# A change to a kernel

A Trainium2 kernel in Tile. Each change is traced through the code before it is run; then its result is given, and at the end why.

## The inputs

From the reference program:

~~~python
kernel_name = 'mk_seq_preln_d2_jaxref_r8_53b847'
~~~

The reference program's inputs, by name, type and shape:

~~~text
L0_attn_x: float32 [4, 1024, 128]
L0_attn_W_kv: float32 [128, 32]
L0_attn_g_kv: float32 [32]
L0_attn_W_kdec: float32 [32, 128]
L0_attn_W_vdec: float32 [32, 128]
L0_attn_W_q: float32 [128, 64]
L0_attn_W_qdec: float32 [64, 128]
L0_attn_W_krope: float32 [128, 512]
L0_attn_W_qrope: float32 [64, 512]
L0_attn_W_o: float32 [128, 128]
L0_ffn_router_w: float32 [128, 8]
L0_ffn_router_b: float32 [8]
L0_ffn_w1: float32 [8, 128, 1024]
L0_ffn_w2: float32 [8, 512, 128]
L1_attn_Wqkv: float32 [384, 128]
L1_attn_bqkv: float32 [384]
L1_attn_Wout: float32 [128, 128]
L1_attn_bout: float32 [128]
L1_attn_Wgate: float32 [128, 128]
L1_attn_bgate: float32 [128]
L1_attn_pos_bias: float32 [38, 16]
L1_ffn_ln_gamma: float32 [128]
L1_ffn_ln_beta: float32 [128]
L1_ffn_abel_w: float32 [128, 128]
L1_ffn_abel_b: float32 [128]
L1_ffn_moe_gate_w: float32 [128, 8]
L1_ffn_moe_gate_b: float32 [8]
L1_ffn_ew1: float32 [8, 128, 256]
L1_ffn_eb1: float32 [8, 256]
L1_ffn_ew2: float32 [8, 256, 128]
L1_ffn_eb2: float32 [8, 128]
L1_ffn_gens: float32 [3, 128, 128]
L1_ffn_gc_w: float32 [256, 1]
L1_ffn_gc_b: float32 [1]
~~~

## The kernel

This version passes the check below. Parts that the changes do not touch are left out, as marked.

~~~python
import itertools
from contextlib import ExitStack
import numpy as np
import concourse.bass as bass
import concourse.tile as tile
from concourse import bass_isa, mybir
from concourse.masks import make_identity
from concourse._compat import with_exitstack
F32 = mybir.dt.float32
BF16 = mybir.dt.bfloat16
I32 = mybir.dt.int32
AF = mybir.ActivationFunctionType
# ... lines 13 to 15 left out
P = 128
B, T, D = 4, 1024, 128
NB = T // P
NT = B * NB
H = 16
NPAIR = H // 2
ROPE, HD = 32, 8
# ... lines 23 to 40 left out
DIST = P - 1 + WIN
HSLOT = 32
# ... lines 43 to 46 left out
NROT = 3
# ... lines 48 to 51 left out
def shape_constants():
# ... lines 53 to 61 left out
    return {
# ... lines 63 to 73 left out
        "c_ninth": (
            np.arange(P)[:, None] % (2 * HSLOT) == np.array([HD, HSLOT + HD])
        ).astype(np.float32),
        "c_even": (
            np.arange(P)[:, None] // HSLOT % 2 == np.arange(2)
# ... lines 79 to 83 left out
def fused_layers(ctx: ExitStack, tc: tile.TileContext, a: dict, out: bass.AP):
    nc = tc.nc
    ctx.enter_context(nc.allow_non_contiguous_dma(reason="small per-partition vectors"))
    const = ctx.enter_context(tc.tile_pool(name="const", bufs=1))
    small = ctx.enter_context(tc.tile_pool(name="small", bufs=3))
    def load(name, shape, src, eng=None):
        t = const.tile(shape, F32, tag=name, name=name)
        (eng or nc.sync).dma_start(out=t, in_=src)
        return t
    def row_bcast(name, src, n):
        return load(name, [P, n], src.partition_broadcast(P), nc.gpsimd)
# ... lines 95 to 121 left out
    for b in range(1, B):
# ... lines 123 to 128 left out
    b_gate = load("b_gate", [P, 1], a["L1_attn_bgate"].rearrange("(p o) -> p o", o=1))
    w_out = load("w_out", [P, D], a["L1_attn_WoutT"])
# ... lines 131 to 145 left out
    def layer_norm(src):
        stats = small.tile([P, NB, 6], F32, tag="ln_stats")
        mv = small.tile([P, NB, 2], F32, tag="ln_mv")
        for i in range(NB):
            nc.vector.bn_stats(stats[:, i, :], src[:, i, :])
        for i in range(NB):
            nc.vector.bn_aggr(mv[:, i, :], stats[:, i, :])
        rstd = small.tile([P, NB], F32, tag="ln_rstd")
        nc.scalar.activation(rstd, mv[:, :, 1], AF.Sqrt, bias=ln_eps)
        nc.vector.reciprocal(rstd, rstd)
        return mv, rstd
    def normalize(dst, src, mv, rstd, i):
        nc.vector.tensor_scalar(
            dst, src, mv[:, i, 0:1], rstd[:, i : i + 1], ALU.subtract, ALU.mult
        )
    def first_max(oh, l, eq):
        mx = small.tile([P, NB], F32, tag="fm_mx")
# ... lines 163 to 168 left out
        rank = small.tile([P, NB], F32, tag="fm_rank")
# ... lines 170 to 195 left out
    def route(t0, t1, room, ps_1, slack=1):
# ... lines 197 to 217 left out
        xnas, xnT = [room([P, 4, D]) for _ in range(slack)], room([P, 512])
# ... lines 219 to 222 left out
        for b in range(t0 // NB, t1 // NB):
            til = slice(b * NB, (b + 1) * NB)
            own = slice(b * NB - t0, (b + 1) * NB - t0)
            xb = x[:, til, :]
            mv, rstd = layer_norm(xb)
            yield
            for g in range(NB // 4):
                xna = xnas[g % slack]
                for q in range(4):
                    i = g * 4 + q
                    (nc.vector, nc.gpsimd)[q % 2].tensor_scalar(
                        xna[:, q, :], xb[:, i, :], mv[:, i, 0:1], rstd[:, i : i + 1],
                        ALU.subtract, ALU.mult,
                    )
                for _ in range(slack):
# ... lines 238 to 241 left out
                nc.scalar.copy(xnT, ps)
# ... lines 243 to 248 left out
                for _ in range(slack):
                    yield
                ps = ps_1.tile([P, 512], F32, tag="ps1")
                for q in range(4):
                    nc.tensor.matmul(
                        ps[:, q * E : (q + 1) * E], xnT[:, q * P : (q + 1) * P], router_w,
# ... lines 255 to 263 left out
            nc.vector.tensor_tensor(
                lg, lg, mx.unsqueeze(2).to_broadcast([P, NB, E]), ALU.subtract
# ... lines 266 to 270 left out
            for _ in range(slack - 1):
                yield
        ps = ps_1.tile([P, 512], F32, tag="ps1")
# ... lines 274 to 280 left out
        before = room([P, E])
# ... lines 282 to 284 left out
        nc.vector.tensor_tensor(count, upto[:, :, nt - 1], before, ALU.subtract)
        nc.vector.tensor_tensor(uptof, uptof, total, ALU.subtract)
# ... lines 287 to 299 left out
        nc.vector.tensor_tensor(shift, ends, blocks, ALU.subtract)
        nc.vector.scalar_tensor_tensor(
            shift, shift, float(P), before, ALU.mult, ALU.subtract
# ... lines 303 to 341 left out
        for g in range(nt // 4):
# ... lines 343 to 347 left out
            for _ in range(slack):
                yield
        ps = ps_1.tile([P, 512], F32, tag="ps1")
        src = ps[:, : 2 * nblk]
        for t in range(nt):
            nc.tensor.matmul(
                src, inslot[:, t, :], idblk[:, t, :, :].rearrange("p j k -> p (j k)"),
# ... lines 355 to 357 left out
        nc.vector.tensor_copy(srcs, src.rearrange("p (j k) -> p j k", j=2))
# ... lines 359 to 364 left out
    keep = ph0.enter_context(tc.tile_pool(name="keep", bufs=1))
    with ExitStack() as ph:
        pc = ph.enter_context(tc.tile_pool(name="a_c", bufs=1))
        pk = ph.enter_context(tc.tile_pool(name="a_k", bufs=2))
        pw = ph.enter_context(tc.tile_pool(name="a_w", bufs=2))
        ps_v = ph.enter_context(tc.tile_pool(name="a_ps_v", bufs=1, space=PSUM))
        ps_1 = ph.enter_context(tc.tile_pool(name="a_ps_1", bufs=7, space=PSUM))
        ph.enter_context(tc.manual_schedule(engines={mybir.EngineType.PE}))
# ... lines 373 to 395 left out
        def heads_T(dst, nat, g, copy):
# ... lines 397 to 404 left out
            copy(dst[:, g * 4 : g * 4 + 4, :], ps.rearrange("p (q t) -> p q t", t=P))
        norms = {}
        def latents(n):
            b, c = divmod(n, 2)
            xb = x[:, b * NB : (b + 1) * NB, :]
            xns = []
            for q in range(4):
                xn = pw.tile([P, D], F32, tag="xn_nat", bufs=4)
                normalize(xn, xb[:, c * 4 + q, :], *norms[b], c * 4 + q)
                xns.append(xn)
            yield
            xnT = pw.tile([P, 512], F32, tag="xnT", bufs=1)
            ps = ps_1.tile([P, 512], F32, tag="ps1")
            for q in range(4):
                nc.tensor.transpose(ps[:, q * P : (q + 1) * P], xns[q], ident)
            nc.scalar.copy(xnT, ps)
            yield
            ps = ps_1.tile([P, 512], F32, tag="ps1")
            for q in range(4):
                nc.tensor.matmul(
                    ps[:, q * LAT : (q + 1) * LAT], xnT[:, q * P : (q + 1) * P], w_lat,
# ... lines 426 to 432 left out
            rms = small.tile([P, 4], F32, tag="rms")
            nc.vector.tensor_reduce(rms, sq, AX.X, ALU.add)
            nc.scalar.activation(rms, rms, AF.Sqrt, bias=rms_eps, scale=1.0 / KVR)
# ... lines 436 to 445 left out
            latent[n] = xnT, cT
            yield
        latent = {}
        def operands():
            norms[0] = layer_norm(x[:, :NB, :])
            coming = latents(0)
            next(coming)
            for _ in coming:
                yield
            for n in range(B * T // 512):
# ... lines 456 to 461 left out
                qT = (pk if n % 3 else keep).tile(
                    [P, NPAIR, 512], F32, tag="qT", bufs=2 if n % 3 else 1, name="qT"
                )
                xnT, cT = latent.pop(n)
                coming = latents(n + 1) if n + 1 < B * T // 512 else iter(())
                for q in range(4):
                    i = c * 4 + q
                    tok = slice(i * P, (i + 1) * P)
                    of = slice(q * P, (q + 1) * P)
                    if q == 2 and c == 1 and b + 1 < B:
                        norms[b + 1] = layer_norm(x[:, (b + 1) * NB : (b + 2) * NB, :])
                    if q == 3:
                        next(coming, None)
# ... lines 475 to 477 left out
                    nc.tensor.matmul(psk, xnT[:, of], w_krope, start=True, stop=True)
# ... lines 479 to 493 left out
                    ahead = q == 3 and n + 1 < B * T // 512
                    if ahead:
                        next(coming)
                        yield
                    for g in range(2):
                        heads_T(kT[:, :, tok], kn, g, nc.scalar.copy)
                        yield
                    if ahead:
                        next(coming)
                        yield
                    for g in range(2):
                        heads_T(qT[:, :, of], qn, g, (nc.vector.tensor_copy, nc.scalar.copy)[g])
                        if q == 3 and g == 1:
                            ready.append((b, c, kT, va, qT))
                        yield
                    if ahead:
                        next(coming)
                        yield
        def maxima(b, c, kT, va, qT):
            mxs = small.tile([P, 4, 2, H], F32, tag="mxs", bufs=2)
            def turn(m):
# ... lines 515 to 517 left out
                mT = small.tile([H, 512], F32, tag="mT", bufs=2)
                nc.scalar.copy(mT, ps[:H])
                for hh in range(2):
                    r = hh * SLOT + DQK
                    nc.sync.dma_start(
                        out=qT[r : r + 1, :, :], in_=mT[hh * NPAIR : (hh + 1) * NPAIR, :]
                    )
            def over():
                m = small.tile([P, 4, H], F32, tag="m", bufs=2)
# ... lines 527 to 533 left out
            for q in range(4):
                wide = (c * 4 + q + 1) * P
                for pr in range(NPAIR):
                    for k0 in range(0, wide, 512):
# ... lines 538 to 540 left out
                        for hh in range(2):
                            r0 = hh * SLOT
                            sc = ps_1.tile([P, 512], F32, tag="ps1")
                            nc.tensor.matmul(
                                sc[:, :n],
                                qT[r0 : r0 + SLOT, pr, q * P : (q + 1) * P],
# ... lines 547 to 567 left out
        def attend(b, c, kT, va, qT):
            on = pw.tile([P, 4, D], F32, tag="on", bufs=1)
            def normalized(avs, g):
# ... lines 571 to 576 left out
                rden = small.tile([P, 4, 4], F32, tag="rden")
# ... lines 578 to 608 left out
            for g in range(4):
                av = ps_v.tile([P, 512], F32, tag="av")
                for kb in order:
# ... lines 612 to 614 left out
                    def values(g=g, kb=kb, q0=q0, pts=pts, av=av):
                        for hl in range(4):
                            h = 4 * g + hl
                            nc.tensor.matmul(
                                av[hl * VSLOT : (hl + 1) * VSLOT, q0:],
                                va[:, kb, h * VW : h * VW + VSLOT],
                                pts[hl // 2][:, hl % 2, q0:],
# ... lines 622 to 628 left out
                    for pr in (2 * g, 2 * g + 1):
                        sts = []
                        for hh in range(2):
                            r0 = hh * SLOT
                            st = ps_1.tile([P, 512], F32, tag="ps1")
                            nc.tensor.matmul(
                                st[:, q0:],
                                kT[r0 : r0 + SLOT, pr, kb * P : (kb + 1) * P],
                                qT[r0 : r0 + SLOT, pr, q0:],
# ... lines 638 to 641 left out
                        for hh in range(2):
                            nc.scalar.activation(
                                pt[:, hh, q0:], sts[hh][:, q0:], AF.Exp, scale=ATT_SCALE
# ... lines 645 to 663 left out
        def exponential():
# ... lines 665 to 668 left out
            norm = small.tile([P, NROT], F32, tag="x_norm", bufs=1)
            nc.vector.tensor_reduce(norm, gens, AX.X, ALU.add, apply_absolute_value=True)
            nc.gpsimd.partition_all_reduce(norm, norm, P, bass_isa.ReduceOp.max)
            over = small.tile([P, NROT, EXPM_STEPS], F32, tag="x_over", bufs=1)
            for n in range(NROT):
                nc.vector.tensor_scalar(over[:, n, :], pow2, norm[:, n : n + 1], None, ALU.is_lt)
            over_i = small.tile([P, NROT, EXPM_STEPS], I32, tag="x_over_i", bufs=1)
            nc.vector.tensor_copy(over_i, over)
            nc.vector.tensor_scalar(over, over, -0.5, 1.0, ALU.mult, ALU.add)
            scale = small.tile([P, NROT], F32, tag="x_scale", bufs=1)
            nc.vector.tensor_reduce(scale, over, AX.X, ALU.mult)
            am, at, R, RT = [
                pw.tile([P, 2, 512], F32, tag="pt", bufs=4, name="pt")[:, 0, : NROT * P]
                .rearrange("p (n d) -> p n d", d=P) for _ in range(4)
            ]
            ident3 = ident.unsqueeze(1).to_broadcast(mat)
            nc.gpsimd.tensor_tensor(
                am, gens, scale.unsqueeze(2).to_broadcast(mat), ALU.mult
# ... lines 687 to 722 left out
        halves = B * T // 512
        chunks = 3 + 4 * 7
        items = (4 * NPAIR, 8 * NPAIR)
        making = operands()
        taking = (None for n in range(halves) for _ in maxima(*ready[n]))
        made = taken = 0
        def make(upto):
            nonlocal made
            while made < min(int(upto + 1e-6), halves * chunks):
                next(making)
                made += 1
        def take(upto):
            nonlocal taken
            while taken < min(int(upto + 1e-6), B * sum(items)):
                next(taking)
# ... lines 738 to 740 left out
        for k in range(first + items[0]):
# ... lines 742 to 747 left out
            if k % 2 == 0 or k > first + items[0] - 4:
                next(exping, None)
        for _ in exping:
# ... lines 751 to 756 left out
        routing = iter(())
        def start_routing():
            rooms = (
                pk.tile([P, NPAIR, 512], F32, tag="qT", bufs=2, name="qT"),
# ... lines 761 to 766 left out
        for n in range(halves):
# ... lines 768 to 782 left out
            for k, w in enumerate(weights):
# ... lines 784 to 786 left out
                following = next(steps)
# ... lines 788 to 790 left out
                next(routing, None)
# ... lines 792 to 798 left out
                if k == 1 and n == halves - 1:
                    w2 = keep.tile([P, E, NFC * D], F32, tag="qT", name="w2")
# ... lines 801 to 806 left out
        for _ in routing:
# ... lines 808 to 810 left out
    late = ctx.enter_context(
        tc.tile_pool(name="late", bufs=1, side="right", reuse_waits="tile")
# ... lines 813 to 819 left out
    with ph0 as ph:
        one = ph.enter_context(tc.tile_pool(name="f_1", bufs=1, reuse_waits="tile"))
        pw = ph.enter_context(tc.tile_pool(name="f_p", bufs=2, reuse_waits="tile"))
        ps_h = ph.enter_context(tc.tile_pool(name="f_ps_h", bufs=2, space=PSUM, reuse_waits="tile"))
        ps_t = ph.enter_context(tc.tile_pool(name="f_ps_t", bufs=1, space=PSUM, reuse_waits="tile"))
        ps_1 = ph.enter_context(tc.tile_pool(name="f_ps_1", bufs=2, space=PSUM, reuse_waits="tile"))
        ps_y = ph.enter_context(tc.tile_pool(name="f_ps_y", bufs=1, space=PSUM, reuse_waits="tile"))
        ph.enter_context(tc.manual_schedule(
            engines={mybir.EngineType.PE, mybir.EngineType.DVE, mybir.EngineType.Pool}
# ... lines 829 to 833 left out
        def fetch(j):
            (_, src_i, _, xn_d, _, _), k = of_group(j)
# ... lines 836 to 845 left out
        def front(j):
            (_, _, ex_i, _, _, _), k = of_group(j)
# ... lines 848 to 864 left out
        def back(j, hw, e):
            (_, _, _, _, y_d, _), k = of_group(j)
# ... lines 867 to 886 left out
        def tables():
# ... lines 888 to 893 left out
            for _ in range(3):
# ... lines 895 to 897 left out
            bias = one.tile([H, DIST], F32, tag="bias")
            nc.vector.tensor_copy(bias, ps[:H, :DIST])
            rev = one.tile([H, DIST], F32, tag="rev")
            nc.vector.tensor_copy(rev, bias[:, ::-1])
            bias_d = tc.dram_tile([2, H, DIST], F32, name="bias_d")
            nc.sync.dma_start(out=bias_d[0], in_=rev)
            nc.sync.dma_start(out=bias_d[1], in_=bias)
            yield
            w_qk = oc.tile([P, 2, H, HSLOT], F32, tag="w_qk")
# ... lines 907 to 914 left out
            for j in range(3):
                for hl in range(4)[slice(0, 4) if j == 0 else slice(j - 1, 4, 2)]:
                    nc.sync.dma_start(
                        out=b_qk[hl * HSLOT : hl * HSLOT + HD, j, :], in_=bq[min(j, 1), hl]
# ... lines 919 to 947 left out
            for dst, j in ((by_query, 1), (by_key, 0)):
                for h in range(H):
                    row = bias_d[j, h]
                    nc.sync.dma_start(
                        out=dst[:, h, :],
# ... lines 953 to 984 left out
                    x[:, t, :], yg[:, i, :], mp[:, t : t + 1], x[:, t, :], ALU.mult, ALU.add
                )
                if i % 2 == 1:
                    yield
        room = one.tile([P, 3584], F32, tag="room")
        aside = [route(*SORTED[1], Room(room), ps_1, slack=2), tables()]
        def piece():
            while aside:
                try:
                    next(aside[0])
                    return
                except StopIteration:
                    aside.pop(0)
        backs = {}
        first = routed[0][0]
        total = first + SORTED[1][1] - SORTED[1][0] + E - 1
        ahead = 5
        for j in range(ahead):
            fetch(j)
        turn(0)
        for j in range(total + 2):
            if j + ahead == first:
                while len(routed) < 2:
                    piece()
            if j + ahead < total:
                fetch(j + ahead)
            if j < total:
                backs[j] = back(j, *front(j))
            if j + 1 < total:
                turn(j + 1)
            piece()
            if j - 1 in backs:
                next(backs[j - 1])
            piece()
            if j - 2 in backs:
                next(backs.pop(j - 2))
            if j - 2 == first:
                for b in range(B - 2):
                    aside.append(outputs(b, pw.tile([P, NB, D], F32, tag="yg", name="yg")))
                aside.insert(-1, statistics())
# ... lines 1025 to 1031 stand in the diff
        xb = x[:, b * NB : (b + 1) * NB, :]
        def stats_of(src):
            stats = small.tile([P, NB, 6], F32, tag="ln_stats")
            mv = small.tile([P, NB, 2], F32, tag="ln_mv")
            for i in range(NB):
                nc.vector.bn_stats(stats[:, i, :], src[:, i, :])
                if i % 4 == 3:
                    yield
            for i in range(NB):
                nc.vector.bn_aggr(mv[:, i, :], stats[:, i, :])
            rstd = small.tile([P, NB], F32, tag="ln_rstd")
# ... lines 1043 to 1050 stand in the diff
            )
        mv, rstd = yield from stats_of(xb)
        for i in range(NB):
            normalized(xl[:, i, :], xb[:, i, :], mv, rstd, i)
        yield
        mv, rstd = yield from stats_of(xl)
        nc.gpsimd.tensor_tensor(xb, xb, xl, ALU.add)
        for g in range(NB // 4):
            xn = [xn_of() for q in range(4)]
            for q in range(4):
                normalized(xn[q], xl[:, g * 4 + q, :], mv, rstd, g * 4 + q)
            yield
            ps = ps_1.tile([P, 512], F32, tag="ps1")
            for q in range(4):
                nc.tensor.transpose(ps[:, q * P : (q + 1) * P], xn[q], ident)
            nc.vector.tensor_scalar(
                xnT[:, g * 512 : (g + 1) * 512], ps, gamma, beta, ALU.mult, ALU.add
            )
        yield
        ps = ps_1.tile([P, 512], F32, tag="ps1")
        for i in range(NB):
            nc.tensor.matmul(
                ps[:, i * E : (i + 1) * E], xnT[:, i * P : (i + 1) * P], mgate_w,
                start=True, stop=True,
            )
        lg = row()
        nc.vector.tensor_tensor(
            lg, ps[:, : NB * E].rearrange("p (i e) -> p i e", e=E),
            mgate_b.unsqueeze(1).to_broadcast([P, NB, E]), ALU.add,
        )
        yield
        oh1 = row()
        m1 = first_max(oh1, lg, row())
        yield
        nc.vector.scalar_tensor_tensor(lg, oh1, -3e38, lg, ALU.mult, ALU.add)
        oh2 = row()
        m2 = first_max(oh2, lg, row())
        e2 = small.tile([P, NB], F32, tag="e2")
        nc.vector.tensor_tensor(e2, m2, m1, ALU.subtract)
        nc.scalar.activation(e2, e2, AF.Exp)
        yield
        p1 = small.tile([P, NB], F32, tag="p1")
        nc.vector.tensor_scalar(p1, e2, 1.0, None, ALU.add)
        nc.vector.reciprocal(p1, p1)
        nc.vector.tensor_tensor(e2, e2, p1, ALU.mult)
        wt = row()
        nc.vector.tensor_tensor(
            wt, oh1, p1.unsqueeze(2).to_broadcast([P, NB, E]), ALU.mult
        )
        nc.vector.tensor_tensor(
            oh2, oh2, e2.unsqueeze(2).to_broadcast([P, NB, E]), ALU.mult
        )
        nc.vector.tensor_tensor(wt, wt, oh2, ALU.add)
        yield
        wTs = []
        for c in range(T // 512):
            ps = ps_1.tile([P, 512], F32, tag="ps1")
            for q in range(4):
                nc.tensor.transpose(
                    ps[:E, q * P : (q + 1) * P], wt[:, c * 4 + q, :], ident
                )
            wT = wT_of()
            nc.scalar.copy(wT, ps[:E])
            w_d = tc.dram_tile([E, 512], F32, name=f"wt_d{b}{c}")
            nc.sync.dma_start(out=w_d[:, :], in_=wT)
            wTs.append(w_d)
            yield
        prepared[b] = xnT, wTs
    with ph1 as ph:
        pk = ph.enter_context(tc.tile_pool(name="o_k", bufs=2, reuse_waits="tile"))
        pw = ph.enter_context(tc.tile_pool(name="o_p", bufs=2, reuse_waits="tile"))
        ps_v = ph.enter_context(tc.tile_pool(name="o_ps_v", bufs=1, space=PSUM, reuse_waits="tile"))
        ps_s = ph.enter_context(tc.tile_pool(name="o_ps_s", bufs=2, space=PSUM, reuse_waits="tile"))
        ps_1 = ph.enter_context(tc.tile_pool(name="o_ps_1", bufs=3, space=PSUM, reuse_waits="tile"))
        av = ps_v.tile([P, 512], F32, tag="av")
        zero = pw.tile([P, P], F32, tag="zero", bufs=1)
        nc.gpsimd.memset(zero, 0.0)
        due = []
        def later(steps, do):
            due.append([steps, do])
        def pass_step():
            for item in list(due):
                item[0] -= 1
# ... lines 1134 to 1142 stand in the diff
            va = pk.tile([P, NB, VCOLS], F32, tag="va")
            on = pk.tile([P, NB, D], F32, tag="on")
            of[b] = xnT, gT, va, on
            nc.gpsimd.memset(va, 1.0)
            q_d = tc.dram_tile([T, D], F32, name=f"q_d{b}")
            k_d = tc.dram_tile([REACH + T, D], F32, name=f"k_d{b}")
            v_d = tc.dram_tile([REACH + T, D], F32, name=f"v_d{b}")
            rows[b] = q_d, k_d, v_d
            for d in (k_d, v_d):
                for r in range(0, REACH, P):
                    n = min(P, REACH - r)
# ... lines 1154 to 1167 stand in the diff
            nc.gpsimd.tensor_tensor(
                xb, xb, b_out.unsqueeze(1).to_broadcast([P, NB, D]), ALU.add
            )
            def of_tokens(c, j):
                ps = ps_1.tile([P, 512], F32, tag="ps1")
                for q in range(4):
                    nc.tensor.matmul(
                        ps[:, q * D : (q + 1) * D],
                        xnT[:, c * 512 + q * P : c * 512 + (q + 1) * P],
                        w_qkv[:, j * D : (j + 1) * D], start=True, stop=True,
                    )
                return ps.rearrange("p (q d) -> p q d", q=4)
            def store(d, c, tile):
                r = d.shape[0] - T + c * 512
                nc.sync.dma_start(
                    out=d[r : r + 512, :].rearrange("(q p) d -> p q d", p=P), in_=tile
                )
            for c in range(T // 512):
                for j in range(2):
                    ps = of_tokens(c, j)
                    stage = pw.tile([P, 4, D], F32, tag="stage")
                    bias = b_qkv[:, j * D : (j + 1) * D].unsqueeze(1).to_broadcast([P, 4, D])
                    if j == 0:
                        nc.vector.scalar_tensor_tensor(
                            stage, ps, L1_SCALE, bias, ALU.mult, ALU.add
                        )
                    else:
                        nc.vector.tensor_tensor(stage, ps, bias, ALU.add)
                    store((q_d, k_d)[j], c, stage)
                    yield
            for c in range(T // 512):
# ... lines 1199 to 1205 stand in the diff
                    "p q (h d) -> p q h d", d=VW
                )[:, :, :, :HD]
                nc.vector.tensor_tensor(
                    vac, ps.rearrange("p q (h d) -> p q h d", d=HD),
                    b_qkv[:, 2 * D :].rearrange("p (h d) -> p h d", d=HD).unsqueeze(1)
                    .to_broadcast([P, 4, H, HD]), ALU.add,
                )
                stage = pw.tile([P, 4, D], F32, tag="stage")
                nc.scalar.copy(stage.rearrange("p q (h d) -> p q h d", d=HD), vac)
                store(v_d, c, stage)
                yield
        def chunk_of_operands(n, c):
            b, g = units[n]
            xnT = of[b][0]
            qT, kT = made[n]
            tok = slice(c * 512, (c + 1) * 512)
            for j in range(2):
                ps = ps_1.tile([P, 512], F32, tag="ps1")
                nc.tensor.matmul(
                    ps, w_qk[:, j, 4 * g : 4 * g + 4, :].rearrange("p h s -> p (h s)"),
                    xnT[:, tok], start=True, stop=True,
                )
                if j == 0:
                    nc.scalar.activation(
                        qT[:, tok], ps, AF.Identity, bias=b_qk[:, 0, g : g + 1],
                        scale=L1_SCALE,
                    )
                else:
                    for pl in range(2):
                        nc.scalar.activation(
                            kT[:, pl, tok], ps, AF.Identity,
                            bias=b_qk[:, 1 + pl, g : g + 1], scale=even[:, pl : pl + 1],
                        )
# ... lines 1239 to 1245 stand in the diff
                pk.tile([P, T], F32, tag="qT", bufs=3, name="qT"),
                pk.tile([P, 2, T], F32, tag="kT", bufs=3, name="kT"),
# ... lines 1248 to 1256 stand in the diff
            shape = [P, NB, NFAR, 4]
            def __init__(self, n):
                self.b, self.g = units[n]
            def rows_of(self, d, tag):
                t = pw.tile([P, NB * NFAR, 4 * HD], F32, tag=tag, bufs=1, name=tag)
                for o, off in enumerate(FAR):
                    nc.sync.dma_start(
                        out=t.rearrange("p (i o) d -> p i o d", o=NFAR)[:, :, o, :],
                        in_=d[REACH - off : REACH - off + T, self.g * 32 : (self.g + 1) * 32]
                        .rearrange("(i p) d -> p i d", p=P),
                    )
                return t
            def load_keys(self):
                self.k = self.rows_of(rows[self.b][1], "far_k")
                self.q = pw.tile([P, NB, 4 * HD], F32, tag="far_q", bufs=1, name="far_q")
                nc.sync.dma_start(
                    out=self.q,
                    in_=rows[self.b][0][:, self.g * 32 : (self.g + 1) * 32].rearrange(
                        "(i p) d -> p i d", p=P
                    ),
                )
            def load_values(self):
                self.v = self.rows_of(rows[self.b][2], "far_v")
            def scores(self):
                prod = pw.tile([P, NB * NFAR, 4 * HD], F32, tag="far_prod", bufs=1, name="prod")
                nc.gpsimd.tensor_tensor(
                    prod.rearrange("p (i o) d -> p i o d", o=NFAR),
                    self.k.rearrange("p (i o) d -> p i o d", o=NFAR),
                    self.q.unsqueeze(2).to_broadcast([P, NB, NFAR, 4 * HD]), ALU.mult,
                )
                part = prod.rearrange("p r (h d) -> p r h d", d=HD)
                for n in (4, 2):
                    nc.gpsimd.tensor_tensor(
                        part[:, :, :, :n], part[:, :, :, :n], part[:, :, :, n : 2 * n], ALU.add
                    )
                self.s = pw.tile([P, NB * NFAR, 4], F32, tag="far_s", name="far_s")
                nc.gpsimd.tensor_tensor(self.s, part[:, :, :, 0], part[:, :, :, 1], ALU.add)
                nc.gpsimd.tensor_tensor(
                    self.s, self.s,
# ... lines 1296 to 1298 left out
            def maxima(self):
                self.m = small.tile([P, NB, 4], F32, tag="far_m", name="far_m")
# ... lines 1301 to 1303 left out
            def subtract(self, mxs):
                s = self.s.rearrange("p (i o) h -> p i o h", o=NFAR)
                nc.gpsimd.tensor_tensor(
                    s, s, mxs.rearrange("p l i -> p i l").unsqueeze(2).to_broadcast(self.shape),
                    ALU.subtract,
# ... lines 1309 to 1322 left out
                ):
                    t = pw.tile([P, NB, w], F32, tag=tag, name=tag)
                    nc.gpsimd.tensor_tensor(
                        part[:, :, :2], part[:, :, :2], part[:, :, 2:4], ALU.add
                    )
                    nc.gpsimd.tensor_tensor(t, part[:, :, 0], part[:, :, 1], ALU.add)
                    nc.gpsimd.tensor_tensor(t, t, part[:, :, 4], ALU.add)
                    self.sums.append(t)
        fars = {}
        maxs_of = {}
        def maxima(n):
            b, g = units[n]
            qT, kT = made[n]
            mxs = pw.tile([P, 4, NB], F32, tag="mxs")
            maxs_of[n] = mxs
            for i in range(NB):
                k0 = max(0, i * P - MAXO)
                w = (i + 1) * P - k0
                sc = ps_s.tile([P, 2, 512], F32, tag="st", name="sc")
                for pl in range(2):
                    for hh in range(2):
                        r0 = hh * 2 * HSLOT
                        nc.tensor.matmul(
                            sc[:, hh, pl * 256 : pl * 256 + w],
                            qT[r0 : r0 + 2 * HSLOT, i * P : (i + 1) * P],
                            kT[r0 : r0 + 2 * HSLOT, pl, k0 : k0 + w], start=True, stop=True,
                        )
                sm = pw.tile([P, 4, WIN], F32, tag="sm", bufs=1)
                nc.vector.tensor_tensor(
                    sm[:, :, :w], sc.rearrange("p h (l c) -> p (h l) c", l=2)[:, :, :w],
                    by_query[:, 4 * g : 4 * g + 4, :w][:, :, ::-1], ALU.add,
                )
                nc.vector.tensor_reduce(mxs[:, :, i], sm[:, :, :w], AX.X, ALU.max)
                yield
            def over():
                near = mxs.rearrange("p l i -> p i l")
                nc.vector.tensor_tensor(near, near, fars[n].m, ALU.max)
                later(1, turn)
            def turn():
                ps = ps_1.tile([P, 512], F32, tag="ps1")
# ... lines 1363 to 1374 stand in the diff
            qT, kT = made.pop(n)
            gT, va, on = of[b][1:]
            avs = {}
            def normalized(c):
                ps = ps_1.tile([P, 512], F32, tag="ps1")
                for q in range(4):
                    nc.tensor.transpose(
                        ps[:, q * P : (q + 1) * P], avs[c][:, q * P : (q + 1) * P], ident
                    )
                pv = ps.rearrange("p (q h s) -> p q h s", q=4, s=VSLOT)
                fv, fs = fars[n].sums
                rden = small.tile([P, 4, 4], F32, tag="rden")
                nc.vector.tensor_tensor(
                    rden, pv[:, :, :, HD], fs[:, c * 4 : c * 4 + 4, :], ALU.add
                )
                nc.vector.reciprocal(rden, rden)
                own = on[:, c * 4 : c * 4 + 4, g * 32 : (g + 1) * 32].rearrange(
                    "p q (h d) -> p q h d", d=HD
                )
                nc.vector.tensor_tensor(
                    own, pv[:, :, :, :HD],
                    fv[:, c * 4 : c * 4 + 4, :].rearrange("p q (h d) -> p q h d", d=HD), ALU.add,
                )
                nc.vector.tensor_tensor(
                    own, own, rden.unsqueeze(3).to_broadcast([P, 4, 4, HD]), ALU.mult
                )
                if g == 3:
                    later(1, lambda: turned(c))
            def turned(c):
                ps = ps_1.tile([P, 512], F32, tag="ps1")
                for q in range(4):
                    nc.tensor.transpose(
# ... lines 1407 to 1413 stand in the diff
                for q in range(4):
                    o = po[:, q * D : (q + 1) * D]
                    nc.tensor.matmul(
                        o, acc[:, q * P : (q + 1) * P], w_out, start=True, stop=True
                    )
                xt = x[:, b * NB + c * 4 : b * NB + c * 4 + 4, :]
                nc.vector.tensor_tensor(
                    xt, xt, po.rearrange("p (q d) -> p q d", d=D), ALU.add
                )
            for kb in range(NB):
                q0 = kb * P
                w = min(WIN, T - q0)
                st = ps_s.tile([P, 2, 512], F32, tag="st")
                for pl in range(2):
                    for hh in range(2):
                        r0 = hh * 2 * HSLOT
                        nc.tensor.matmul(
                            st[:, hh, pl * 256 : pl * 256 + w],
                            kT[r0 : r0 + 2 * HSLOT, pl, q0 : q0 + P],
                            qT[r0 : r0 + 2 * HSLOT, q0 : q0 + w],
                            start=True, stop=True,
                        )
                sb = pw.tile([P, 4, WIN], F32, tag="sb")
                nc.vector.tensor_tensor(
                    sb[:, :, :w], st.rearrange("p h (l c) -> p (h l) c", l=2)[:, :, :w],
                    by_key[:, 4 * g : 4 * g + 4, WIN - w :][:, :, ::-1], ALU.add,
                )
                pt = pw.tile([P, 4, WIN], F32, tag="pt")
                nc.scalar.activation(pt[:, :, :w], sb[:, :, :w], AF.Exp)
                def values(kb=kb, q0=q0, w=w, pt=pt):
                    cut = min(w, 512 - q0 % 512)
                    for lo, hi in ((0, cut), (cut, w)):
                        if lo == hi:
                            continue
                        for hl in range(4):
                            hv = (4 * g + hl) * VW
                            c0 = (q0 + lo) % 512
                            nc.tensor.matmul(
                                av[hl * VSLOT : (hl + 1) * VSLOT, c0 : c0 + hi - lo],
                                va[:, kb, hv : hv + VSLOT],
                                pt[:, hl, lo:hi],
                                start=(kb == 0), stop=(kb == NB - 1),
                                skip_group_check=True,
                            )
                    c, q = divmod(kb, 4)
                    if q == 0:
                        avs[c] = pw.tile([P, 512], F32, tag="avs", name="avs")
                    cols = slice(q * P, (q + 1) * P)
                    nc.scalar.copy(avs[c][:, cols], av[:, cols])
                    if c == 0:
                        nc.scalar.copy(av[:, cols], zero)
                    if q == 3:
                        later(2, lambda: normalized(c))
                yield values
# ... lines 1468 to 1474 stand in the diff
            next(making)
        maxs = (None for n in range(len(units)) for _ in maxima(n))
        spare = pk.tile([P, NB, D], F32, tag="on", name="on")
        last = itertools.chain(*[outputs(b, spare) for b in range(B - 2, B)])
        fars[0] = Far(0)
        for k in range(NB + lead):
# ... lines 1481 to 1489 stand in the diff
                fars[1] = Far(1)
                fars[1].load_keys()
            if k == NB:
                fars[0].maxima()
            if k == NB + 1:
                fars[0].subtract(maxs_of.pop(0))
                fars[1].scores()
            if k == NB + 2:
                fars[0].values()
            pass_step()
        waiting = []
        preparing = None
        def prepare_first():
            yield from prepare(
                0, ps_1, first_xnT,
                pk.tile([P, T], F32, tag="gT", name="gT").rearrange("p (i d) -> p i d", d=D),
                lambda: pw.tile([P, D], F32, tag="xn_nat", bufs=4, name="xn_nat"),
                lambda: pw.tile([P, 512], F32, tag="acc", name="acc")[:E],
# ... lines 1508 to 1513 stand in the diff
            if n + 3 == len(units):
                preparing = prepare_first()
            attending = attend(n)
            for s in range(NB):
                next(maxs, None)
# ... lines 1519 to 1526 stand in the diff
                    for _ in making:
                        pass
                if n + 1 < len(units):
                    if s == 3:
                        fars[n + 1].maxima()
                        fars[n + 1].load_values()
                    if s == 6:
                        fars[n + 1].subtract(maxs_of.pop(n + 1))
                if n + 2 < len(units):
                    if s == 3:
                        fars[n + 2] = Far(n + 2)
                        fars[n + 2].load_keys()
                    if s == 6:
                        fars[n + 2].scores()
                if n + 1 < len(units) and s == 7:
                    fars[n + 1].values()
                pass_step()
                waiting = following
            fars.pop(n - 1, None)
        for values in waiting:
            values()
        while due:
            pass_step()
        for _ in preparing:
            pass
    with ExitStack() as ph:
        one = ph.enter_context(tc.tile_pool(name="m_1", bufs=1, reuse_waits="tile"))
        pw = ph.enter_context(tc.tile_pool(name="m_p", bufs=2, reuse_waits="tile"))
        ps_h = ph.enter_context(tc.tile_pool(name="m_ps_h", bufs=4, space=PSUM, reuse_waits="tile"))
        ps_y = ph.enter_context(tc.tile_pool(name="m_ps_y", bufs=2, space=PSUM, reuse_waits="tile"))
        ps_1 = ph.enter_context(tc.tile_pool(name="m_ps_1", bufs=2, space=PSUM, reuse_waits="tile"))
        ph.enter_context(tc.manual_schedule(engines={mybir.EngineType.PE}))
        NF = FF1 // P
        steps = E * NF
        nchunk = B * T // 512
        wbs, wTs, hds, abs_, mTs = {}, {}, {}, {}, {}
        ones = one.tile([P, P], F32, tag="ones")
        nc.gpsimd.memset(ones, 1.0)
        abel_b = one.tile([P, 4, D], F32, tag="abel_b")
# ... lines 1566 to 1573 left out
        def prepare_next(b):
            yield from prepare(
                b, ps_1, pw.tile([P, T], F32, tag="xnT", name="xnT"),
                pw.tile([P, NB, D], F32, tag="xl", bufs=1, name="xl"),
                lambda: pw.tile([P, D], F32, tag="xn", bufs=8, name="xn"),
                lambda: pw.tile([E, 512], F32, tag="wT", name="wT"),
                pw.tile([P, 6, NB, E], F32, tag="narrow", bufs=1, name="narrow"),
# ... lines 1581 to 1591 left out
        def hidden(n):
# ... lines 1593 to 1601 left out
            nc.scalar.activation(hd, ps, AF.Gelu, bias=eb1[:, e, f : f + 1])
# ... lines 1603 to 1621 left out
        def mixed(k):
# ... lines 1623 to 1642 left out
            nc.vector.tensor_tensor(mix, moe, ab, ALU.subtract)
            yield
            gate = small.tile([P, 4], F32, tag="gate")
# ... lines 1646 to 1652 left out
            nc.scalar.activation(gate, gate, AF.Sigmoid, bias=gc_b)
# ... lines 1654 to 1664 left out
        def piece():
            while aside:
                try:
                    next(aside[0])
# ... lines 1669 to 1675 left out
        for n in range(nchunk * steps):
            k, s = divmod(n, steps)
            b, c = divmod(k, T // 512)
            if s == 0:
# ... lines 1680 to 1682 left out
                if c == 0 and b + 1 < B:
# ... lines 1684 to 1691 left out
            if s == 0:
                mTs[k] = mT = ps_y.tile([P, 512], F32, tag="mT", name="mT")
                nc.tensor.matmul(mT, eb2, wTs[k], start=True, stop=False)
# ... lines 1695 to 1702 left out
def kernel(**inputs):
# ... lines 1704 to 1719 left out
    out = nc.dram_tensor("out_0", (B, T, D), F32, kind="ExternalOutput").ap()
# ... lines 1721 to 1724 left out
~~~

## The check

Each version is built for the chip and then run in the instruction-level simulator with its race detector on. The run must end, and the outputs must be finite and agree with the reference within bounds. A version can fail by a data race, a semaphore race, a deadlock, NaN or inf, wrong values, a read of memory that it has not written, or a refusal by the build. The simulator fills memory that was never written with NaN and refuses most reads of bytes that still belong to an earlier tile. Tile gives a tile its slot at its first write; tiles of one tag take their slots in the order in which the code first writes them, while other ready work may be reordered; a deadlock over slots is found when the kernel is built.

## Change 1, to the kernel above

~~~diff
--- before.py
+++ after.py
@@ -1025,7 +1025,7 @@
         while aside:
             piece()
     prepared = {}
-    def prepare(b, ps_1, xnT, xl, xn_of, wT_of, narrow):
+    def prepare(b, ps_1, xnT, xl, xn_of, wT_of, narrow, by_scalar=False):
         rows = iter(range(6))
         def row():
             return narrow[:, next(rows)]
@@ -1043,8 +1043,17 @@
             nc.scalar.activation(rstd, mv[:, :, 1], AF.Sqrt, bias=ln_eps)
             yield
             nc.vector.reciprocal(rstd, rstd)
+            if by_scalar:
+                nc.vector.scalar_tensor_tensor(
+                    mv[:, :, 0], mv[:, :, 0], -1.0, rstd, ALU.mult, ALU.mult
+                )
             return mv, rstd
         def normalized(dst, src, mv, rstd, i):
+            if by_scalar:
+                nc.scalar.activation(
+                    dst, src, AF.Identity, bias=mv[:, i, 0:1], scale=rstd[:, i : i + 1]
+                )
+                return
             eng = (nc.vector, nc.gpsimd)[i % 2]
             eng.tensor_scalar(
                 dst, src, mv[:, i, 0:1], rstd[:, i : i + 1], ALU.subtract, ALU.mult
@@ -1134,9 +1143,13 @@
                 if item[0] <= 0:
                     due.remove(item)
                     item[1]()
+        half_b = small.tile([P, 1], F32, tag="half_b", name="half_b")
+        nc.gpsimd.tensor_scalar(half_b, b_gate, 0.5, None, ALU.mult)
+        nc.gpsimd.tensor_scalar(w_out, w_out, 0.5, None, ALU.mult)
         of = {}
         made = {}
         rows = {}
+        sharers = {}
         def shared(b):
             xnT = pk.tile([P, T], F32, tag="xnT")
             gT = pk.tile([P, T], F32, tag="gT")
@@ -1154,14 +1167,19 @@
                     nc.sync.dma_start(out=d[r : r + n, :], in_=zero[:n])
             xb = x[:, b * NB : (b + 1) * NB, :]
             mv, rstd = layer_norm(xb) if b > 0 else first_norm
+            nmr = small.tile([P, NB], F32, tag="nmr", name="nmr")
+            nc.vector.scalar_tensor_tensor(nmr, mv[:, :, 0], -1.0, rstd, ALU.mult, ALU.mult)
             for c in range(T // 512):
+                xns = [pw.tile([P, D], F32, tag="xn_nat", bufs=4, name="xn_nat") for q in range(4)]
+                for q, xn in enumerate(xns):
+                    i = c * 4 + q
+                    nc.scalar.activation(
+                        xn, xb[:, i, :], AF.Identity, bias=nmr[:, i : i + 1],
+                        scale=rstd[:, i : i + 1],
+                    )
+                yield
                 ps = ps_1.tile([P, 512], F32, tag="ps1")
-                for q in range(4):
-                    xn = pw.tile([P, D], F32, tag="xn_nat", bufs=4)
-                    nc.vector.tensor_scalar(
-                        xn, xb[:, c * 4 + q, :], mv[:, c * 4 + q, 0:1],
-                        rstd[:, c * 4 + q : c * 4 + q + 1], ALU.subtract, ALU.mult,
-                    )
+                for q, xn in enumerate(xns):
                     nc.tensor.transpose(ps[:, q * P : (q + 1) * P], xn, ident)
                 nc.scalar.copy(xnT[:, c * 512 : (c + 1) * 512], ps)
                 yield
@@ -1199,7 +1217,7 @@
                 tok = slice(c * 512, (c + 1) * 512)
                 ps = ps_1.tile([P, 512], F32, tag="ps1")
                 nc.tensor.matmul(ps, w_gate, xnT[:, tok], start=True, stop=True)
-                nc.scalar.activation(gT[:, tok], ps, AF.Sigmoid, bias=b_gate)
+                nc.scalar.activation(gT[:, tok], ps, AF.Tanh, bias=half_b, scale=0.5)
                 yield
                 ps = of_tokens(c, 2)
                 vac = va[:, c * 4 : c * 4 + 4, : H * VW].rearrange(
@@ -1239,7 +1257,9 @@
                 yield
         def operands(n):
             b, g = units[n]
-            sharing = shared(b) if g == 0 else iter(())
+            if g == 0 and b not in sharers:
+                sharers[b] = shared(b)
+            sharing = sharers[b] if g == 0 else iter(())
             if n > 0:
                 yield from sharing
             made[n] = (
@@ -1248,9 +1268,10 @@
             )
             for c in range(T // 512):
                 if n == 0:
-                    next(sharing)
-                    if c > 0:
-                        yield
+                    for _ in range(2 if c == 0 else 6):
+                        next(sharing)
+                        if c > 0:
+                            yield
                 yield from chunk_of_operands(n, c)
             yield from sharing
         class Far:
@@ -1363,12 +1384,9 @@
                 nc.tensor.transpose(ps[: 4 * NB, :P], mxs.rearrange("p l i -> p (l i)"), ident)
                 mT = pw.tile([4 * NB, P], F32, tag="mT")
                 nc.scalar.activation(mT, ps[: 4 * NB, :P], AF.Copy, scale=-1.0)
-                for hl in range(4):
-                    r = hl * HSLOT + HD
-                    nc.sync.dma_start(
-                        out=qT[r : r + 1, :].rearrange("o (i t) -> o i t", t=P),
-                        in_=mT[hl * NB : (hl + 1) * NB, :],
-                    )
+                nc.sync.dma_start(
+                    out=qT[HD::HSLOT, :].rearrange("l (i t) -> l i t", t=P), in_=mT.rearrange("(l i) t -> l i t", l=4),
+                )
             later(1, over)
         def attend(n):
             b, g = units[n]
@@ -1407,7 +1425,9 @@
                         ps[:, q * P : (q + 1) * P], on[:, c * 4 + q, :], ident
                     )
                 acc = pw.tile([P, 512], F32, tag="acc")
-                nc.vector.tensor_tensor(acc, ps, gT[:, c * 512 : (c + 1) * 512], ALU.mult)
+                nc.vector.scalar_tensor_tensor(
+                    acc, gT[:, c * 512 : (c + 1) * 512], 1.0, ps, ALU.add, ALU.mult
+                )
                 later(1, lambda: projected(c, acc))
             def projected(c, acc):
                 po = ps_1.tile([P, 512], F32, tag="ps1")
@@ -1468,7 +1488,10 @@
         units = [(b, g) for b in range(B) for g in range(4)]
         lead = 3
         ph.enter_context(tc.manual_schedule(
-            engines={mybir.EngineType.PE, mybir.EngineType.DVE, mybir.EngineType.Pool}
+            engines={
+                mybir.EngineType.PE, mybir.EngineType.DVE, mybir.EngineType.Pool,
+                mybir.EngineType.SP,
+            }
         ))
         making = itertools.chain(operands(0), operands(1))
         for _ in range(3):
@@ -1481,9 +1504,9 @@
             next(maxs)
             for _ in range(2):
                 next(making, None)
+            if k == 2:
+                fars[0].load_keys()
             if k == 3:
-                fars[0].load_keys()
-            if k == 4:
                 fars[0].scores()
                 fars[0].load_values()
             if k == 7:
@@ -1508,6 +1531,7 @@
                 pk.tile([P, NB, D], F32, tag="on", name="on").rearrange(
                     "p i d -> p (i d)"
                 )[:, : 6 * NB * E].rearrange("p (r i e) -> p r i e", r=6, e=E),
+                by_scalar=True,
             )
         for n in range(len(units)):
             making = operands(n + 2) if n + 2 < len(units) else preparing
@@ -1519,8 +1543,15 @@
                 following = [next(attending)]
                 for values in waiting:
                     values()
-                for _ in range(1 if n + 2 < len(units) and units[n + 2][1] else 3):
-                    next(making, None)
+                for _ in range(2 if n + 2 < len(units) and not units[n + 2][1] else 1):
+                    if next(making, making) is making and n + 2 < len(units):
+                        b, g = units[n + 2]
+                        if g > 1 and b + 1 < B:
+                            if b + 1 not in sharers:
+                                sharers[b + 1] = shared(b + 1)
+                            next(sharers[b + 1], None)
+                        elif preparing is not None:
+                            next(preparing, None)
                 if n > 0:
                     next(last, None)
                 if s == NB - lead - 1 and n + 2 < len(units):
~~~

### Trace

1. The hunks in order.
 - `prepare` gains `by_scalar`; `stats_of` then rewrites `mv[:, :, 0]`, and `normalized` runs on ScalarE.
 - `half_b` (tag `half_b`, [128,1]) is new; `w_out` is scaled in place; dict `sharers` is new.
 - `shared` normalizes on ScalarE through `nmr`, tag `xn_nat` (4 buffers), with one more yield per `c`.
 - The gate becomes `AF.Tanh` with `half_b` and `scale=0.5`; later `acc = (gT + 1) * ps`.
 - `operands` takes its generator from `sharers`; for n = 0 it advances it 2 and then 6 times.
 - `turn` replaces four DMAs by one, from `mT.rearrange("(l i) t -> l i t", l=4)` to `qT[HD::HSLOT, :]`.
 - SP joins `manual_schedule`.
 - `fars[0].load_keys()` moves from k = 3 to k = 2; `scores()` and `load_values()` move from k = 4 to k = 3.
 - The main loop pumps `sharers` and `preparing` when `making` is exhausted.

2. Normalization algebra. `nmr = (mean * -1) * rstd`, and Identity gives `rstd*x + nmr = (x - mean)*rstd`. The Trainium skill's ScalarE page states `func(scale * in + bias)` with [128,1] pointer operands, so both are legal. In `prepare`, `mv` is rewritten after `reciprocal(rstd, rstd)` and before the return, once for each fresh `mv`. The values agree.

3. Gate algebra. sigmoid(z + b) = 0.5*(1 + tanh(0.5*z + 0.5*b)). `half_b` is 0.5*b_gate, `scale=0.5` covers z, and `w_out` carries the outer 0.5. The line `acc, gT[...], 1.0, ps, ALU.add, ALU.mult` has one PSUM input on VectorE, which is legal. `half_b` and `w_out` are written by GpSimd in SBUF before any generator starts. This closes at those two lines.

4. Yields of `shared(0)`, counted anew. Normalize and transpose: 2 per `c`, giving s1 to s4. The loop over `c` and `j` with `store((q_d, k_d)[j], c, stage)`: s5 (q, c=0), s6 (k, c=0), s7 (q, c=1), s8 (k, c=1). The last loop yields after the gate and after `store(v_d, c, stage)`: s9 (gate 0), s10 (v, c=0), s11 (gate 1), s12 (v, c=1).

5. Yields of `operands(0)`. At c = 0, `range(2)` runs s1 and s2 without yielding; `chunk_of_operands(0, 0)` yields once per `j`: o1, o2. At c = 1, `range(6)` yields after each: o3 = s3, o4 = s4, o5 = s5, o6 = s6, o7 = s7, o8 = s8. Then chunk (0, 1) gives o9, o10. `yield from sharing` gives o11 = s9, o12 = s10, o13 = s11, o14 = s12.

6. Progress in the lead loop. `for _ in range(3): next(making)` reaches o3. Each k does two `next(making, None)` before the `if k ==` tests: after k=0 o5, k=1 o7, k=2 o9, k=3 o11, k=4 o13, k=5 o15. At k = 0, `maxima` needs the first chunk of `qT` and `kT`, which o1 and o2 wrote; at k = 4, i = 4 needs the second chunk, which o9 wrote during k = 2 and o10 during k = 3. Those reads are covered.

7. Does `load_keys` at k = 2 find its rows? It reads `rows[0][1]` and `rows[0][0]`, k_d0 and q_d0. Their last store is s8 = o8, emitted in k = 2 before the test (o9 reached). It is covered.

8. Does `load_values` at k = 3 find its rows? It reads `rows[0][2]`, v_d0, rows `REACH - off` to `REACH - off + T` for each `off` in `FAR`. At that point the generator stands at o11 = s9: only the gate of chunk 0 has been emitted. `store(v_d, 0, ...)` is o12 and `store(v_d, 1, ...)` is o14, emitted in k = 4 and k = 5. Only the first REACH rows of v_d0 have been written, from `zero`. Each offset's window spans T rows, so unless off is at least T it takes in token rows.

9. Check the count against the version before. There `shared` yielded 10 times: 2, then 4, then 4. `operands(0)` gave o1, o2 (chunk), o3 (s2), o4, o5 (chunk), o6 to o13 (s3 to s10). At k = 4 the progress was 3 + 2*5 = 13, exactly the last v store. At k = 3 it was 11, and the last k store was o9. So the old placement fitted with no slack for values; now the last value store moved to o14 while the read moved to 11. The count stands.

10. Can dependency tracking rescue it? Tile takes dependencies from the order in which the code issues accesses. The load comes first, so the later stores become writes after a read and wait for it. SP is also held to code order now. The DMAs of `load_values` therefore read token rows of v_d0 that nobody has written. The `far_v` tile feeds `fars[0].values()` at k = NB + 2, hence `fars[0].sums` and `own`.

11. The single DMA in `turn`. `mT` is [32, 128], so the source pattern is l stepping 8 partitions, i stepping 1 partition, t. The DMA page warns that an SBUF-side pattern whose non-leading dim steps whole partitions builds and runs but mis-addresses: the partition comes from dim 0 only, and i would step along the same partition past `mT`'s 512-byte row. The destination side, partitions 8, 40, 72, 104 with free dims i and t, is sound. On the stated rule this source reads bytes outside `mT`. It is issued only after `over` and `turn`, which follow i = 7 of `maxima(0)`, so later than k = 3.

12. The pumping of `sharers`. For n = 4, operands(6) yields 4 times at s = 0 to 3, and `shared(2)` starts at s = 4. Batch 0's last `values` run at s = 0, `normalized(1)` at s = 1, `turned` at s = 2, `projected` at s = 3, so its `va` and `gT` are finished with. Of the 12 steps, 8 are done by the end of n = 5, and the remainder comes through `yield from sharing`. `load_keys` for unit 8 at n = 6, s = 3 comes after s8. This place closes.

13. Weighing. Certain and earliest is step 8: `fars[0].load_values()` at k = 3 is issued ahead of both stores into v_d0. The simulator fills unwritten memory with NaN, so the read is of memory never written; NaN further on would be its consequence. Second is step 11, a source outside its tile by the DMA rule. The forecast is a failure by a read of unwritten memory.

Verdict before the run: it reads memory that it has not written, or goes out of bounds (chance of passing: 5 in 100).

### Result

The version produced NaN or inf.

~~~text
NonfiniteError: v_d0_11434 has 31232 nan elements, 95.3125%
~~~

## Trying a fix

Step 8 found it: 31232 is 95.3125% of 32768, T × 32 window elements. The other 48 rows are zeros; 976 token rows are unwritten at k = 3. By step 5 the load needs o14, reached at k = 5. Step 11's source needs separate DMAs.

~~~diff
--- before.py
+++ after.py
@@ -1385,7 +1385,10 @@
                 mT = pw.tile([4 * NB, P], F32, tag="mT")
                 nc.scalar.activation(mT, ps[: 4 * NB, :P], AF.Copy, scale=-1.0)
-                nc.sync.dma_start(
-                    out=qT[HD::HSLOT, :].rearrange("l (i t) -> l i t", t=P), in_=mT.rearrange("(l i) t -> l i t", l=4),
-                )
+                for hl in range(4):
+                    r = hl * HSLOT + HD
+                    nc.sync.dma_start(
+                        out=qT[r : r + 1, :].rearrange("o (i t) -> o i t", t=P),
+                        in_=mT[hl * NB : (hl + 1) * NB, :],
+                    )
             later(1, over)
         def attend(n):
@@ -1509,4 +1512,5 @@
             if k == 3:
                 fars[0].scores()
+            if k == 5:
                 fars[0].load_values()
             if k == 7:
~~~

After the two advances of k = 5 the generator stands past o14, so both value stores precede the load, and `fars[0].values()` at k = NB + 2 still follows it. The four DMAs take each source's partitions from its leading dimension, as the passing version did. The remaining risk is a slot deadlock from SP in code order or from the earlier pumping of `sharers`; batch 0's last uses precede the new writes, so a pass is likely. Chance of passing: 80 in 100.

The patched version passed the check.

The pass bears out the order: at `k == 5` the load follows both value stores, which cures the fault in the simulator; the patched version was not run on a chip. It gives up part of the change: the load stands two steps later than the change put it, and `turn` has four DMAs again. No run tested the `turn` hunk alone, so step 11's fault is not proven by this pass. That the other 48 rows are zero rows is inferred from the message's count, since `FAR` is left out.

## Why change 1 failed

The check's rule decides the case: DRAM never written is NaN. Tile orders accesses as the code issues them, so a store issued later can only wait for this read. Before the change, `load_values` stood at k = 4 with 13 advances, and the last value store was exactly the 13th.

A chip would be harmed too (not run): the code issues the load first, so it would fetch old DRAM contents as values.

The trace in hindsight. Steps 4 to 8 reach the cause. Step 13 and the verdict name the wrong class of failure: a read of unwritten memory, with NaN only further on. The check reported NaN, and the message names `v_d0` itself, the load's source.

Step 8 left the offsets open because `FAR` is not printed; the message points to an offset of 48.

Step 11's single `mT` DMA was not tested: it is issued later than the failing load, and the patched version replaces it by four DMAs with partition slices `mT[hl * NB : (hl + 1) * NB, :]`.

To carry over. When a change adds yields to a generator that a loop advances by fixed counts, or moves a load placed by loop index, recount the advance at which each DRAM store is issued, and check that every load placed by loop index still comes after the store it reads.
